# A change to a kernel

A Trainium2 kernel in raw Bass. Each change is traced through the code before it is run; then its result is given, and at the end why.

## The inputs

From the reference program:

~~~python
kernel_name = 'mk_flamingo_gated_d4_seqx_r8_242e2e'
~~~

The reference program's inputs, by name, type and shape:

~~~text
x: float32 [16, 64, 128]
ctx_1024: float32 [16, 64, 128]
fside_Bx16_0: float32 [16, 16]
mask_Bx1xSxS2_ff0: float32 [16, 1, 64, 64]
g_xattn: float32 [4]
g_ffn: float32 [4]
L0_xattn_Wq: float32 [128, 128]
L0_xattn_bq: float32 [128]
L0_xattn_Wk: float32 [128, 128]
L0_xattn_bk: float32 [128]
L0_xattn_Wv: float32 [128, 128]
L0_xattn_bv: float32 [128]
L0_ffn_W1: float32 [512, 128]
L0_ffn_b1: float32 [512]
L0_ffn_W2: float32 [128, 512]
L0_ffn_b2: float32 [128]
L0_ffn_scale: float32 []
L1_xattn_ln1_w: float32 [128]
L1_xattn_ln1_b: float32 [128]
L1_xattn_ln2_w: float32 [128]
L1_xattn_ln2_b: float32 [128]
L1_xattn_Wq: float32 [128, 1024]
L1_xattn_Wkv: float32 [128, 2048]
L1_xattn_Wout: float32 [1024, 128]
L1_ffn_clip_x: float32 [1]
L1_ffn_clip_down: float32 [1]
L1_ffn_w_gate: float32 [352, 128]
L1_ffn_w_up: float32 [352, 128]
L1_ffn_w_down: float32 [128, 352]
L2_xattn_wo_w: float32 [128, 128]
L2_xattn_wo_b: float32 [128]
L2_ffn_router_w: float32 [8, 128]
L2_ffn_gate_w: float32 [8, 352, 128]
L2_ffn_up_w: float32 [8, 352, 128]
L2_ffn_down_w: float32 [8, 128, 352]
L3_xattn_W_Q: float32 [128, 128]
L3_xattn_b_Q: float32 [128]
L3_xattn_W_K: float32 [128, 128]
L3_xattn_b_K: float32 [128]
L3_xattn_W_V: float32 [128, 128]
L3_xattn_b_V: float32 [128]
L3_xattn_W_O: float32 [128, 128]
L3_xattn_b_O: float32 [128]
L3_ffn_w1: float32 [8, 128, 512]
L3_ffn_b1: float32 [8, 512]
L3_ffn_w2: float32 [8, 512, 128]
L3_ffn_b2: float32 [8, 128]
L3_ffn_wr: float32 [128, 8]
L3_ffn_br: float32 [8]
~~~

## The kernel

This version passes the check below. Parts that the changes do not touch are left out, as marked.

~~~python
from contextlib import ExitStack
import concourse.bass as bass
# ... lines 3 to 8 stand in the diff
RMAX = bass.bass_isa.ReduceOp.max
P = 128
B, S = 16, 64
NT = B * S // P
NTOK = B * S
NG, GT = 2, 512
TPG = GT // P
HP, NH = 8, 16
DK = P // NH
D1 = 64
INNER = NH * D1
EPS = 1e-5
QMAX = 127.0
# ... lines 22 to 29 stand in the diff
    shape = list(a.shape)
    shape[axis] = n
    return a.to_broadcast(shape)
def wait_past(eng, sem, n):
    if not isinstance(n, int) or n > 0:
        eng.wait_ge(sem, n)
def within(i):
    return not isinstance(i, int) or 0 <= i < NT
class Chain:
    def __init__(self, eng, sem, base=0):
        self.eng, self.sem, self.n, self.base = eng, sem, 0, base
    def __call__(self, ins):
        self.n += 1
# ... lines 43 to 49 stand in the diff
    with ExitStack() as ctx:
        def sb(name, shape, dt=F32):
            return ctx.enter_context(nc.sbuf_tensor(name, shape, dt))
        def ps(name, shape, dt=F32):
            return ctx.enter_context(nc.psum_tensor(name, shape, dt))
        def sem(name):
            return ctx.enter_context(nc.semaphore(name))
        X = sb("X", [P, NT, P])
        C = sb("C", [P, NT, P])
        ctxT = sb("ctxT", [P, NTOK])
        packed = sb("packed", [P, sum(n for _, n in PACK)])
        place, at = {}, 0
# ... lines 62 to 68 stand in the diff
        TG = sb("TG", [P, 8])
        stats = sb("stats", [P, NT, 6])
# ... lines 71 to 78 left out
        XN = sb("XN", [P, NT, P])
        XNT = sb("XNT", [P, NTOK])
        CT = sb("CT", [P, NTOK])
        wkv0 = sb("wkv0", [P, 2 * P])
        bkv0 = sb("bkv0", [P, 2 * P])
# ... lines 84 to 93 stand in the diff
        wo2 = sb("wo2", [P, P])
        bo2 = sb("bo2", [1, P])
# ... lines 96 to 104 left out
        b2_3 = sb("b2_3", [NE, P])
        QT = sb("QT", [P, HP * P])
        KALL = sb("KALL", [P, HP * P])
        KM = sb("KM", [P, 2, 2048])
# ... lines 109 to 121 left out
        SQ = KM[:, 0, :].rearrange("p (t n) -> p t n", t=NT)
        nt = sb("nt", [P, NT * 32])
        ss = sb("ss", [P, NT * 32])
# ... lines 125 to 131 stand in the diff
        GM = KM[:, 0, :].rearrange("p (c n) -> p c n", n=NTOK)
        FM = sb("FM", [P, FF // 2, P])
# ... lines 134 to 150 left out
        SIL = sb("SIL", [P, 2, GT])
        TMP = sb("TMP", [P, NTOK])
        lg = sb("lg", [P, NT, NE])
        l1st = sb("l1st", [P, NT])
        eq = sb("eq", [P, NT, NE])
# ... lines 156 to 165 stand in the diff
        pD = ps("pD", [P, GT])
        pE = ps("pE", [P, GT])
        pT = pE[:].bitcast(BF16)
        ld_x, ld_c, ld_c0, ld_ctx, ld_l0, ld_l0f, ld_l1, ld_l1f, ld_l2, ld_l3 = [
            sem("ld_" + n) for n in ("x", "context", "consts", "ctx", "l0", "l0f", "l1", "l1f", "l2", "l3")]
        cst = sem("cst")
        zeroed = sem("zeroed")
        tg_ready = sem("tg_ready")
        ln_bn, ln_ch, ln_var, ln_rstd, ln_xn, ln_tr, ln_T = [
            sem("ln_" + n) for n in ("bn", "ch", "var", "rstd", "xn", "tr", "T")]
        dch, ach = sem("dve_chain"), sem("act_chain")
        pch = sem("pool_chain")
        a0 = {n: sem("a0_" + n) for n in ("kv", "kvc", "sq", "ss", "rn", "kvn", "outer", "kvm", "q", "qc", "o", "x")}
        f0 = {n: sem("f0_" + n) for n in ("fac", "ones", "p", "pm", "e", "em", "h", "gelu", "g", "gm", "b2", "o", "x")}
        a1 = {n: sem("a1_" + n) for n in ("q", "qmul", "qadd", "k", "kc", "v", "vc", "ct", "s", "sub", "exp", "ch",
                                          "norm", "tr", "et", "av", "ot", "o", "x")}
        f1 = {n: sem("f1_" + n) for n in ("wb", "wt", "wtc", "sd", "sb", "so", "amax", "all", "ex", "xq", "xt", "xtc",
# ... lines 183 to 198 stand in the diff
                sp.dma_start(dst, A[name]).then_inc(s, 16)
            load(ctxT[:], "ctxT", ld_ctx)
# ... lines 201 to 213 left out
            sp.wait_ge(zeroed, 1)
# ... lines 215 to 219 left out
            for dst, name in ((wo2, "wo2"), (bo2, "bo2"), (amask, "amask"), (rt2, "rt2")):
                load(dst[:], name, ld_l2)
# ... lines 222 to 257 stand in the diff
                    pool.wait_ge(cst, 2)
                pool.tensor_tensor(rstd[:], var[:], mhalf[:, 0:NT], ALU.pow).then_inc(ln_rstd, 1)
# ... lines 260 to 262 left out
            pool.memset(KM[:, 0, :], 0.0).then_inc(zeroed, 1)
            ln(3)
            ln(4)
            def shift(i):
                for h in range(2):
# ... lines 268 to 272 left out
                    for hp in range(4):
                        sh = SH[:, 4 * h + hp, bass.ds(i * 2, 2)]
                        last = pool.tensor_tensor(qt[:, 2 * hp:2 * hp + 2, :], km[:, 2 * hp:2 * hp + 2, :],
# ... lines 276 to 292 left out
            def prep(a, i, k):
# ... lines 294 to 296 left out
                pool.tensor_tensor(KM[:, k, 0:512].rearrange("p (b r s) -> p b r s", b=2, r=4),
                                   bc(a["kall"][:, bass.ds(i * P, P)].rearrange("p (b s) -> p b s", b=2), 2, 4),
                                   bc(bc(qmask, 2, S), 1, 2), ALU.mult).then_inc(s["qk"], 1)
# ... lines 300 to 303 left out
            for n, a in enumerate(ATT):
# ... lines 305 to 312 left out
                with pool.Fori(1, NT // 2) as j:
# ... lines 314 to 319 stand in the diff
            act.wait_ge(ld_c0, 16)
            act.activation(TG[:], gates, ACT.Tanh).then_inc(tg_ready, 1)
            def turned(k, dst, w=None, b=None):
                t = turn_of(k)
                act.wait_ge(ln_tr, 2 * t + 1)
                if w is None:
                    act.copy(dst[:, 0:GT], pB[:, 0, :]).then_inc(ln_T, 1)
                else:
                    act.activation(dst[:, 0:GT], pB[:, 0, :], ACT.Identity, scale=w, bias=b).then_inc(ln_T, 1)
# ... lines 329 to 356 left out
            def keys(i):
                for h in range(2):
                    act.wait_ge(a1["k"], i * 2 + h + 1)
                    for x in range(2):
                        r = slice(64 * x, 64 * x + 64)
                        last = act.copy(km1[r, 4 * h:4 * h + 4, :, x, :],
                                        pB[r, h, :].rearrange("p (h b s) -> p h b s", h=4, b=2))
                    last.then_inc(a1["kc"], 1)
            def values(i):
                for b in range(2):
                    act.wait_ge(a1["v"], i * 2 + b + 1)
                    for x in range(2):
                        r = slice(64 * x, 64 * x + 64)
                        last = act.copy(vm1[r, b, :, 64 * x:64 * x + 64],
                                        pB[r, b, :].rearrange("p (h d) -> p h d", h=HP))
                    last.then_inc(a1["vc"], 1)
            def exps(i):
                act.wait_ge(a1["sub"], i + 1)
                act.activation(E[:], E[:], ACT.Exp, scale=float(D1) ** -0.5).then_inc(a1["exp"], 1)
            def weights(i):
# ... lines 377 to 383 stand in the diff
                    weights(i - 1)
# ... lines 385 to 395 left out
            act.activation(qs[:, 4:6], clips, ACT.Exp, scale=-1.0).then_inc(f1["ex"], 1)
            act.wait_ge(f1["xt"], 1)
            act.copy(XQT[:], pT).then_inc(f1["xtc"], 1)
# ... lines 399 to 406 left out
            for n, a in enumerate(ATT):
# ... lines 408 to 422 left out
                def etx(i):
                    for h in range(2):
                        act.wait_ge(s["tr"], i * 2 + h + 1)
                        act.copy(ET[:, 4 * h:4 * h + 4, :].rearrange("p h q -> p (h q)"), pC[:, h, :]).then_inc(s["et"], 1)
                def otx(i):
                    act.wait_ge(s["otr"], i + 1)
                    act.copy(OT[:, 0, :], pE[:, 0:P]).then_inc(s["ot"], 1)
# ... lines 430 to 438 left out
                with act.Fori(2, NT) as i:
                    step(i)
# ... lines 441 to 477 stand in the diff
            dve.wait_ge(ld_l0, 48)
            for t in range(NT):
                dve.wait_ge(a0["kv"], t + 1)
                dve.tensor_tensor(KV[:, t, :], (pA, pC)[t % 4 // 2][:, t % 2, 0:2 * P], bkv0[:], ALU.add
# ... lines 482 to 487 stand in the diff
                dve.bn_stats(stats[:, t, :], src[:, t, :]).then_inc(ln_bn, 1)
            def ln(k, src, dst, turned=None, w=None, b=None):
# ... lines 490 to 497 left out
                dve.tensor_tensor(var[:], m2[:], dd[:], ALU.add).then_inc(ln_var, 1)
# ... lines 499 to 547 left out
            for j, first in enumerate((1, 2, 9, 10)):
                last = dve.tensor_copy(FAC[:, j, :].rearrange("p (k b) -> p k b", k=4),
# ... lines 550 to 558 left out
            for c in range(FF):
                half = slice(64 * (c % 2), 64 * (c % 2) + 64)
                even = pD[half, P:2 * P].rearrange("p (t c) -> p c t", c=4)
                last = dve.tensor_tensor(FM[half, c // 2, :].rearrange("p (k t) -> p k t", k=4),
# ... lines 563 to 565 left out
            dve.tensor_tensor(X[:], X[:], bc(b2g[:], 1, NT), ALU.add).then_inc(f0["b2"], 1)
# ... lines 567 to 596 left out
            def queries(i):
                for h in range(2):
# ... lines 599 to 601 left out
                    for hp in range(4):
                        sl = slice(2 * hp, 2 * hp + 2)
                        last = dve.tensor_tensor(
# ... lines 605 to 669 left out
            dve.tensor_scalar(gsc[:], wsc[:, 0:6], qs[:, 2:3], None, ALU.mult).then_inc(f1["all"], 1)
            for n in range(NG * 3):
# ... lines 672 to 679 left out
                last = dve.tensor_reduce(hmx[:, n:n + 1], hf, AXX, ALU.max, apply_absolute_value=True)
# ... lines 681 to 698 left out
            for n, a in enumerate(ATT):
# ... lines 700 to 704 left out
                for q in range(4):
                    dve.wait_ge(s["v"], q + 1)
                    src = (pD[:], pC[:, 0, :], pC[:, 1, :], pD[:])[q]
                    for w in range(2):
                        last = dve.tensor_scalar(
# ... lines 710 to 727 left out
                def subtract(i):
# ... lines 729 to 745 left out
                def residualx(i):
                    dve.wait_ge(s["o"], i + 1)
                    xt = X[:, i, :]
# ... lines 749 to 772 left out
                with dve.Fori(2, NT) as i:
# ... lines 774 to 840 stand in the diff
                return pe.matmul(o, l, r, start=start, stop=stop, skip_group_check=True)
            def turn(k, src):
                for t in range(NT):
                    pe.wait_ge(ln_xn, NT * k + t + 1)
# ... lines 845 to 874 left out
            for t in range(NT):
                if t % 4 == 0:
                    pe.wait_ge(a0["qc"], t // 4 + 1)
                for b in range(2):
                    c0 = t * P + b * 64
# ... lines 880 to 894 left out
            def hidden(n):
                g, c = n // FF, n % FF
                wait_past(pe, f0["gelu"], n - 1)
                sl = slice(g * GT, g * GT + GT)
                mm(pA[:, n % 2, :], w1_0[:, c * P:c * P + P], XNT[:, sl], stop=False)
                mm(pA[:, n % 2, :], EM[:, c, :], PM[:, sl], start=False).then_inc(f0["h"], 1)
            hidden(0)
            for n in range(NG * FF):
# ... lines 903 to 905 left out
                if n % 2:
                    pe.wait_ge(f0["gelu"], n + 1)
                    wait_past(pe, f0["gm"], n // 2 - 1)
                    sl = slice(g * GT, g * GT + GT)
# ... lines 910 to 977 left out
            def transpose(i):
                pe.wait_ge(a1["norm"], i + 1)
                wait_past(pe, a1["ot"], i * 2)
                for hp in range(HP):
                    ins = pe.transpose(pC[:, hp // 4, (hp % 4) * P:(hp % 4) * P + P], ev1[:, hp, :], ident)
                    if hp % 4 == 3:
                        ins.then_inc(a1["tr"], 1)
# ... lines 985 to 993 left out
            def output(i):
                pe.wait_ge(a1["ot"], i * 2 + 2)
                wait_past(pe, a1["x"], i)
                for hp in range(HP):
                    ins = mm(pD[:, 0:P], OT[:, hp, :], wo1[:, hp, :], start=(hp == 0), stop=(hp == HP - 1))
                ins.then_inc(a1["o"], 1)
# ... lines 1000 to 1025 left out
            for n in range(NG * 3):
                g, c = n // 3, n % 3
                wait_past(pe, f1["h"], n - 1)
                sl = slice(g * GT, g * GT + GT)
# ... lines 1030 to 1038 left out
            for n, a in enumerate(ATT):
# ... lines 1040 to 1044 left out
                else:
                    pe.wait_ge(ld_l3, 128)
                    for g in range(NG):
                        mm(pA[:, g, :], wqk3[:, 0, :], XNT[:, g * GT:g * GT + GT]).then_inc(s["qkv"], 1)
                        mm(pB[:, g, :], wqk3[:, 1, :], ctxT[:, g * GT:g * GT + GT]).then_inc(s["qkv"], 1)
# ... lines 1050 to 1060 left out
                    ins.then_inc(s["v"], 1)
                ev = E[:].rearrange("p (h x) s -> p h (x s)", x=2)
# ... lines 1063 to 1071 stand in the diff
                def turn_output(i):
                    pe.wait_ge(s["on"], i + 1)
                    wait_past(pe, s["ot"], i)
                    pe.transpose(pE[:, 0:P], O[:].rearrange("p h d -> p (h d)"), ident).then_inc(s["otr"], 1)
                def transpose(i):
                    pe.wait_ge(s["exp"], i + 1)
                    wait_past(pe, s["on"], i)
                    wait_past(pe, s["et"], i * 2)
                    for hp in range(HP):
                        ins = pe.transpose(pC[:, hp // 4, (hp % 4) * P:(hp % 4) * P + P], ev[:, hp, :], ident)
                        if hp % 4 == 3:
                            ins.then_inc(s["tr"], 1)
                def output(i):
                    pe.wait_ge(s["ot"], i + 1)
                    wait_past(pe, s["x"], i * (2 if n == 0 else 1))
                    if n == 0:
                        mm(pD[:, 0:P], ones[0:1, :], a["bo"][:], stop=False)
                    mm(pD[:, 0:P], OT[:, 0, :], a["wo"][:], start=(n == 1)).then_inc(s["o"], 1)
# ... lines 1090 to 1110 left out
                with pe.Fori(1, NT // 2) as j:
                    step(j * 2, 0)
# ... lines 1113 to 1120 stand in the diff
                    o = pC[:, 0, t * NE:t * NE + NE]
# ... lines 1122 to 1176 stand in the diff
    from concourse.bass_utils import run_bass_kernel_spmd as run
    v = {k: np.asarray(a) for k, a in inputs.items()}
# ... lines 1179 to 1184 stand in the diff
    small = {
        "ident": np.eye(P, dtype=np.float32),
# ... lines 1187 to 1191 left out
        "qmask": (part[:, None] % 32 // DK == np.arange(4)[None, :]).astype(np.float32),
        "gates": np.broadcast_to(np.stack([v["g_xattn"], v["g_ffn"]], 1).reshape(1, 8), (P, 8)),
# ... lines 1194 to 1199 stand in the diff
        "x": tiles(v["x"]), "ctx": tiles(v["ctx_1024"]), "ctxT": lay(v["ctx_1024"].reshape(NTOK, P).T),
        "tokmask": (part[:, None] % B == tok[None, :] // S).astype(np.float32),
# ... lines 1202 to 1211 left out
        "wg_a": lay(v["L1_ffn_w_gate"][:256].reshape(2, P, P).transpose(1, 0, 2)), "wg_b": lay(v["L1_ffn_w_gate"][256:]),
        "wu_a": lay(v["L1_ffn_w_up"][:256].reshape(2, P, P).transpose(1, 0, 2)), "wu_b": lay(v["L1_ffn_w_up"][256:]),
# ... lines 1214 to 1227 stand in the diff
    out = nc.dram_tensor("out", (B, S, P), F32, kind="ExternalOutput").ap()
    flamingo(nc, A, out)
    r = run(nc, [{"in_" + k: a for k, a in L.items()}], core_ids=[0])
    return r.results[0]["out"]
~~~

## The check

Each version is built for the chip and then run in the instruction-level simulator with its race detector on. The run must end, and the outputs must be finite and agree with the reference within bounds. A version can fail by a data race, a semaphore race, a deadlock, NaN or inf, wrong values, a read of memory that it has not written, or a refusal by the build. The simulator fills memory that was never written with NaN and refuses most reads of bytes that still belong to an earlier tile.

## Change 1, to the kernel above

~~~diff
--- before.py
+++ after.py
@@ -3,6 +3,8 @@
 from concourse import mybir
 F32 = mybir.dt.float32
 BF16 = mybir.dt.bfloat16
+U32 = mybir.dt.uint32
+I32 = mybir.dt.int32
 ALU = mybir.AluOpType
 ACT = mybir.ActivationFunctionType
 AXX = mybir.AxisListType.X
@@ -22,8 +24,10 @@
 ROUND = 1.5 * 2.0 ** 23
 NE = 8
 I2, I3 = 352, 512
-CH2 = [(0, 128), (128, 128), (256, 96)]
-CH3 = [(c * 128, 128) for c in range(4)]
+NSLOT = NT + NE - 1
+FIRST = 3
+EXP2 = (2 * 3 * P, 3 * P)
+EXP3 = (4 * P + 4, 4 * P)
 FF = 4
 def bc(ap, axis, n):
     a = ap.unsqueeze(axis)
@@ -43,7 +47,7 @@
         ins.then_inc(self.sem, 1)
         self.eng.wait_ge(self.sem, self.n + self.base)
 PACK = [("ident", P), ("bdiag", P), ("hmask", NH), ("par", 2), ("erank", NE), ("gates", 8), ("lnw", 4), ("bq0", 1),
-        ("bqk3", 2), ("clips", 2), ("lscale", 1), ("kmask", 4), ("qmask", 4)]
+        ("bqk3", 2), ("clips", 2), ("lscale", 1), ("kmask", 4), ("qmask", 4), ("before", P), ("tileno", NSLOT)]
 LNS = ["ctx", "l0x", "l0f", "l1a", "l1b", "l1f", "l2x", "l2f", "l3x", "l3f"]
 TURNED = [n for n in LNS if n not in ("l1a", "l1f")]
 def flamingo(nc, A, out):
@@ -62,7 +66,7 @@
         for name, n in PACK:
             place[name] = packed[:, at:at + n]
             at += n
-        ident, bdiag, hmask, par, erank, gates, lnw, bq0, bqk3, clips, lscale, kmask, qmask = [place[n] for n, _ in PACK]
+        ident, bdiag, hmask, par, erank, gates, lnw, bq0, bqk3, clips, lscale, kmask, qmask, before, tileno = [place[n] for n, _ in PACK]
         identb = sb("identb", [P, P], BF16)
         tokmask = sb("tokmask", [P, NTOK])
         ones = sb("ones", [P, P])
@@ -84,10 +88,11 @@
         wq0 = sb("wq0", [P, P])
         w1_0 = sb("w1_0", [P, FF * P])
         w2_0 = sb("w2_0", [P, FF, P])
-        wq1 = sb("wq1", [P, INNER])
-        wk1 = sb("wk1", [P, INNER])
-        wv1 = sb("wv1", [P, 2, INNER // 2])
-        wo1 = sb("wo1", [P, HP, P])
+        WALL = sb("WALL", [P, NE * sum(EXP2)])
+        wq1 = WALL[:, 0:INNER]
+        wk1 = WALL[:, INNER:2 * INNER]
+        wv1 = WALL[:, 2 * INNER:3 * INNER].rearrange("p (x n) -> p x n", x=2)
+        wo1 = WALL[:, 3 * INNER:4 * INNER].rearrange("p (h n) -> p h n", h=HP)
         SH = sb("SH", [P, HP, B])
         SC = sb("SC", [P, HP, B])
         WR = sb("WR", [P, 9, P])
@@ -125,7 +130,7 @@
         rn = sb("rn", [P, NT * 32])
         KVM = VALL[:].rearrange("p b h n -> p (b h n)")[:, 0:NT * 2 * P].rearrange("p (t b n) -> p t b n", t=NT, b=2)
         gdiag = sb("gdiag", [P, P])
-        HT = sb("HT", [P, FF, NTOK])
+        HT = WALL[:, 4 * INNER:4 * INNER + FF * NTOK].rearrange("p (c n) -> p c n", c=FF)
         FAC = sb("FAC", [P, 4, 64])
         PM = sb("PM", [65, NTOK])
         EM = sb("EM", [65, 4, P])
@@ -156,10 +161,23 @@
         mg = sb("mg", [P, NT, NE])
         gate3 = sb("gate3", [P, NT])
         mgT = CT[0:NE, :]
-        HB = HT[:, 0:2, :].rearrange("p a (b n) -> p (a b) n", n=GT)
-        wA = [sb(f"wA{k}", [P, 2 * I2]) for k in range(2)]
-        wB = [sb(f"wB{k}", [P, 4]) for k in range(2)]
-        wD = [sb(f"wD{k}", [P, 4, P]) for k in range(2)]
+        ends = sb("ends", [P, 3, 4 + NE])
+        count = sb("count", [P, NE])
+        starts = sb("starts", [P, NE])
+        slotf = sb("slotf", [P, NT])
+        slot = sb("slot", [P, NT], U32)
+        past = sb("past", [P, NSLOT, NE])
+        tef = sb("tef", [P, NSLOT])
+        te = sb("te", [P, NSLOT], I32)
+        flat = KM[:].rearrange("p a n -> p (a n)")
+        XS = flat[:, 0:2 * P].rearrange("p (r d) -> p r d", r=2)
+        HB = flat[:, 2 * P:2 * P + 2 * GT].rearrange("p (r n) -> p r n", r=2)
+        XST = sb("XST", [P, 2, P])
+        YS = sb("YS", [P, 2, P])
+        WST = sb("WST", [P, 2, sum(EXP2)])
+        zeros = WST[:, 0, 0:NT * P]
+        xslots = nc.dram_tensor("xslots", (NSLOT * P, P), F32, kind="Internal").ap()
+        yslots = nc.dram_tensor("yslots", (NSLOT * P, P), F32, kind="Internal").ap()
         pAB = ps("pAB", [P, 4, GT])
         pA, pB = pAB[:, 0:2, :], pAB[:, 2:4, :]
         pC = ps("pC", [P, 2, GT])
@@ -183,16 +201,20 @@
                                           "gu", "silu", "h", "hamax", "hall", "hq", "o", "x")}
         names = ["v", "vc", "qk", "vs", "s", "sub", "exp", "ch", "rc", "tr", "et", "av", "on", "otr", "ot", "o", "x"]
         ax = [{n: sem(f"a{k}_" + n) for n in names + more} for k, more in ((2, ["vones", "read"]), (3, ["qkv", "qkvc"]))]
-        names = ["lg", "mg", "w0", "w1", "up", "act", "dn", "acc"]
-        fx = [{n: sem(f"f{k}_" + n) for n in names + more}
-              for k, more in ((2, ["h"]), (3, ["d", "ex", "mt", "mtc", "b", "b2"]))]
+        fx = {n: sem("fx_" + n) for n in (
+            "blank",
+            "lg", "eq", "slot", "te",
+            "d", "ex", "mg", "mt", "mtc", "b", "b2",
+            "sent", "x0", "x1", "all",
+            "tr", "xt", "wa", "wd", "up", "act", "h", "dn", "yc",
+            "y0", "y1", "g0", "g1", "acc")}
         stored = sem("stored")
         block = ctx.enter_context(nc.Block())
         def turn_of(k):
             return TURNED.index(LNS[k])
         ATT = [dict(s=ax[0], qall=XNT, kall=ctxT, wo=wo2, bo=bo2, scale=1.0, masked=True, free="read"),
                dict(s=ax[1], qall=QT, kall=KALL, wo=wo3, bo=bo3, scale=float(DK) ** -0.5, masked=False, free="sub")]
-        MOE = [dict(s=fx[0], chunks=CH2, tg=5), dict(s=fx[1], chunks=CH3, tg=7)]
+        MOE = [dict(cols=EXP2, nch=3), dict(cols=EXP3, nch=4)]
         @block.sync
         def _(sp):
             def load(dst, name, s):
@@ -222,36 +244,51 @@
             for dst, name in ((wqk3, "wqk3"), (wv3, "wv3"), (bv3, "bv3"), (wo3, "wo3"), (bo3, "bo3"),
                               (rt3, "rt3"), (br3, "br3"), (b2_3, "b2_3")):
                 load(dst[:], name, ld_l3)
-            def expert2(e, k):
-                w = fx[0][f"w{k}"]
-                sp.dma_start(wA[k][:, 0:I2], A["gw2"][e, :, :]).then_inc(w, 16)
-                sp.dma_start(wA[k][:, I2:2 * I2], A["uw2"][e, :, :]).then_inc(w, 16)
-                sp.dma_start(wD[k][:, 0:2, :], A["dw2"][e, 0:256, :].rearrange("(c p) n -> p c n", p=P)).then_inc(w, 16)
-                sp.dma_start(wD[k][0:96, 2, :], A["dw2"][e, 256:I2, :]).then_inc(w, 16)
-            def expert3(e, k):
-                w = fx[1][f"w{k}"]
-                sp.dma_start(wA[k][:, 0:I3], A["w13"][e, :, :]).then_inc(w, 16)
-                sp.dma_start(wB[k][:], A["b1_3"][e, :, :]).then_inc(w, 16)
-                sp.dma_start(wD[k][:, :, :], A["w23"][e, :, :].rearrange("(c p) n -> p c n", p=P)).then_inc(w, 16)
-            for fetch, s, units in ((expert2, fx[0], NG * 3), (expert3, fx[1], NG * 4)):
-                if s is fx[1]:
-                    sp.wait_ge(fx[0]["dn"], NE * NG * 3)
-                fetch(0, 0)
-                fetch(1, 1)
-                with sp.Fori(1, NE // 2) as j:
-                    for k in range(2):
-                        sp.wait_ge(s["dn"], j * (2 * units) - units * (1 - k))
-                        fetch(j * 2 + k, k)
+            sp.wait_ge(zeroed, 3)
+            sp.dma_start(xslots[0:NTOK, :].rearrange("(p k) d -> p (k d)", p=P), zeros).then_inc(fx["blank"], 16)
+            rest = NSLOT - NT
+            sp.dma_start(xslots[NTOK:, :].rearrange("(p k) d -> p (k d)", p=P), zeros[:, 0:rest * P]).then_inc(fx["blank"], 16)
+            for n, name in enumerate(("w2all", "w3all")):
+                if n == 0:
+                    sp.wait_ge(f1["o"], 2)
+                else:
+                    sp.wait_ge(fx["wd"], NSLOT)
+                width = NE * sum(MOE[n]["cols"])
+                sp.dma_start(WALL[:, 0:width], A[name]).then_inc(fx["all"], 16)
+                def fetch(k, r):
+                    wait_past(sp, fx["tr"], k + (n * NSLOT - 1))
+                    sp.dma_start(XS[:, r, :], xslots[bass.ds(k * P, P), :]).then_inc(fx[f"x{r}"], 16)
+                def send(k, r):
+                    sp.wait_ge(fx["yc"], k + (n * NSLOT + 1))
+                    sp.dma_start(yslots[bass.ds(k * P, P), :], YS[:, r, :]).then_inc(fx[f"y{r}"], 16)
+                def round_of(k, r):
+                    if not isinstance(k, int) or k + 3 < NSLOT:
+                        fetch(k + 3, 1 - r)
+                    if not isinstance(k, int) or k > 0:
+                        send(k - 1, 1 - r)
+                sp.wait_ge(fx["sent"], (n + 1) * NT * 16)
+                for k in range(3):
+                    fetch(k, k % 2)
+                for k in range(FIRST):
+                    round_of(k, k % 2)
+                with sp.Fori(0, (NSLOT - FIRST) // 2 - 2) as j:
+                    for i in range(2):
+                        round_of(j * 2 + (FIRST + i), (FIRST + i) % 2)
+                for k in range(NSLOT - 4, NSLOT):
+                    round_of(k, k % 2)
+                send(NSLOT - 1, (NSLOT - 1) % 2)
             out_v = out.rearrange("b s d -> (b s) d").rearrange("(t p) d -> p t d", p=P)
-            sp.wait_ge(fx[1]["acc"], NE * NG)
-            sp.dma_start(out_v, X[:]).then_inc(stored, 16)
-            sp.wait_ge(stored, 16)
+            for g in range(NG):
+                sp.wait_ge(fx["acc"], NG + g + 1)
+                sp.dma_start(out_v[:, TPG * g:TPG * g + TPG, :], X[:, TPG * g:TPG * g + TPG, :]).then_inc(stored, 16)
+            sp.wait_ge(stored, NG * 16)
         @block.gpsimd
         def _(pool):
             pool.memset(ones[:], 1.0).then_inc(cst, 1)
             pool.memset(mhalf[:], -0.5).then_inc(cst, 1)
             pool.memset(WR[:], 0.0).then_inc(zeroed, 1)
             pool.memset(VM[:], 0.0).then_inc(zeroed, 1)
+            pool.memset(zeros, 0.0).then_inc(zeroed, 1)
             def ln(k):
                 pool.wait_ge(ln_var, k + 1)
                 if k == 0:
@@ -314,6 +351,34 @@
                     for k in range(2):
                         prep(a, j * 2 + k, k)
                 ln(7 + 2 * n)
+                if n == 0:
+                    pool.wait_ge(fx["blank"], 32)
+                pool.wait_ge(ln_xn, NT * (8 + 2 * n))
+                pool.wait_ge(fx["slot"], n + 1)
+                for t in range(NT):
+                    pool.indirect_dma_start(xslots, bass.IndirectOffsetOnAxis(slot[:, t:t + 1], 0), XN[:, t, :], None
+                                            ).then_inc(fx["sent"], 16)
+                pool.wait_ge(fx["te"], n + 1)
+                pool.wait_ge(fx["all"], 16 * (n + 1))
+                first, second = MOE[n]["cols"]
+                wide = first + second
+                def weights(k, r):
+                    e = pool.value_load(te[0:1, bass.ds(k, 1)], min_val=0, max_val=NE - 1)
+                    wait_past(pool, fx["act"], k + (n * NSLOT - 1))
+                    pool.tensor_copy(WST[:, r, 0:first], WALL[:, bass.ds(e * wide, first)]).then_inc(fx["wa"], 1)
+                    wait_past(pool, fx["dn"], k + (n * NSLOT - 1))
+                    pool.tensor_copy(WST[:, r, first:wide], WALL[:, bass.ds(e * wide + first, second)]
+                                     ).then_inc(fx["wd"], 1)
+                for k in range(FIRST):
+                    weights(k, k % 2)
+                with pool.Fori(0, (NSLOT - FIRST) // 2) as j:
+                    for i in range(2):
+                        weights(j * 2 + (FIRST + i), (FIRST + i) % 2)
+                pool.wait_ge(fx["y0"], (n + 1) * 16 * ((NSLOT + 1) // 2))
+                pool.wait_ge(fx["y1"], (n + 1) * 16 * (NSLOT // 2))
+                for t in range(NT):
+                    pool.indirect_dma_start(XN[:, t, :], None, yslots, bass.IndirectOffsetOnAxis(slot[:, t:t + 1], 0)
+                                            ).then_inc(fx[f"g{t // TPG}"], 16)
         @block.scalar
         def _(act):
             act.preload_act_table(ACT.Exp)
@@ -377,7 +442,7 @@
                 for h in range(2):
                     act.wait_ge(a1["tr"], i * 2 + h + 1)
                     act.copy(ET[:, 4 * h:4 * h + 4, :].rearrange("p h q -> p (h q)"), pC[:, h, :]).then_inc(a1["et"], 1)
-            act.wait_ge(zeroed, 3)
+            act.wait_ge(zeroed, 4)
             def step(i):
                 if within(i - 1):
                     values(i - 1)
@@ -441,37 +506,32 @@
                 step(NT)
                 step(NT + 1)
                 m = MOE[n]
-                s = m["s"]
                 turned(7 + 2 * n, XNT)
                 if n == 0:
                     act.preload_act_table(ACT.Silu)
                 else:
-                    act.wait_ge(s["d"], 1)
-                    act.activation(gate3[:], gate3[:], ACT.Exp).then_inc(s["ex"], 1)
-                    act.wait_ge(s["mt"], 1)
-                    act.copy(mgT[:, 0:GT], pC[0:NE, 0, :]).then_inc(s["mtc"], 1)
-                    act.copy(mgT[:, GT:], pC[0:NE, 1, :]).then_inc(s["mtc"], 1)
+                    act.wait_ge(fx["d"], 1)
+                    act.activation(gate3[:], gate3[:], ACT.Exp).then_inc(fx["ex"], 1)
+                    act.wait_ge(fx["mt"], 1)
+                    act.copy(mgT[:, 0:GT], pC[0:NE, 0, :]).then_inc(fx["mtc"], 1)
+                    act.copy(mgT[:, GT:], pC[0:NE, 1, :]).then_inc(fx["mtc"], 1)
                     act.preload_act_table(ACT.Gelu)
-                nch = len(m["chunks"])
-                units = 2 * NG * nch
-                def experts(j):
-                    for u in range(units):
-                        c = u % nch
-                        w = m["chunks"][c][1]
-                        act.wait_ge(s["up"], j * units + u + 1)
-                        if n == 0:
-                            if u >= 2:
-                                act.wait_ge(s["h"], j * units + u - 1)
-                            act.activation(SIL[0:w, u % 2, :], pA[0:w, u % 2, :], ACT.Silu).then_inc(s["act"], 1)
-                        else:
-                            src = (pA, pB)[u % 4 // 2][:, u % 2, :]
-                            if u >= 4:
-                                act.wait_ge(s["dn"], j * units + u - 3)
-                            b1 = wB[u // (NG * nch)][:, c:c + 1]
-                            act.activation(HB[:, u % 4, :], src, ACT.Gelu, bias=b1).then_inc(s["act"], 1)
-                experts(0)
-                with act.Fori(1, NE // 2) as j:
-                    experts(j)
+                def hidden(k, r):
+                    act.wait_ge(fx["up"], k + (n * NSLOT + 1))
+                    if n == 0:
+                        wait_past(act, fx["h"], k - 1)
+                        act.activation(SIL[:, r, 0:3 * P], pA[:, r, 0:3 * P], ACT.Silu).then_inc(fx["act"], 1)
+                    else:
+                        wait_past(act, fx["dn"], k + (NSLOT - 1))
+                        for c in range(4):
+                            last = act.activation(HB[:, r, c * P:c * P + P], pA[:, r, c * P:c * P + P], ACT.Gelu,
+                                                  bias=WST[:, r, 4 * P + c:4 * P + c + 1])
+                        last.then_inc(fx["act"], 1)
+                for k in range(FIRST):
+                    hidden(k, k % 2)
+                with act.Fori(0, (NSLOT - FIRST) // 2) as j:
+                    for i in range(2):
+                        hidden(j * 2 + (FIRST + i), (FIRST + i) % 2)
         @block.vector
         def _(dve):
             link = Chain(dve, dch)
@@ -482,6 +542,7 @@
                                   ).then_inc(a0["kvc"], 1)
             dve.wait_ge(ld_c0, 16)
             dve.tensor_copy(identb[:], ident)
+            link(dve.memset(ends[:], 0.0))
             dve.wait_ge(tg_ready, 1)
             link(dve.tensor_scalar(gdiag[:], bdiag, TG[:, 0:1], None, ALU.mult))
             def stat(t, src):
@@ -774,67 +835,86 @@
                     step(i)
                 step(NT)
                 step(NT + 1)
-                m = MOE[n]
-                s = m["s"]
                 ln(7 + 2 * n, X, XN, XNT)
-                dve.wait_ge(s["lg"], 1)
+                dve.wait_ge(fx["lg"], 2 * n + 1)
                 link(dve.tensor_copy(lg[:].rearrange("p t e -> p (t e)"), pC[:, 0, 0:NT * NE]))
                 link(dve.tensor_reduce(l1st[:], lg[:], AXX, ALU.max))
                 link(dve.tensor_tensor(eq[:], lg[:], bc(l1st[:], 2, NE), ALU.is_equal))
                 link(dve.tensor_tensor(eq[:], eq[:], bc(erank, 1, NT), ALU.mult))
                 link(dve.tensor_reduce(gate3[:], eq[:], AXX, ALU.max))
-                link(dve.tensor_tensor(eq[:], eq[:], bc(gate3[:], 2, NE), ALU.is_equal))
-                if n == 0:
-                    dve.tensor_scalar(mg[:], eq[:], TG[:, 5:6], None, ALU.mult).then_inc(s["mg"], 1)
-                else:
+                dve.tensor_tensor(eq[:], eq[:], bc(gate3[:], 2, NE), ALU.is_equal).then_inc(fx["eq"], 1)
+                dve.wait_ge(fx["eq"], n + 1)
+                if n == 1:
                     link(dve.tensor_scalar(mg[:], eq[:], -3e38, None, ALU.mult))
                     link(dve.tensor_tensor(mg[:], mg[:], lg[:], ALU.add))
                     link(dve.tensor_reduce(gate3[:], mg[:], AXX, ALU.max))
-                    dve.tensor_tensor(gate3[:], gate3[:], l1st[:], ALU.subtract).then_inc(s["d"], 1)
-                    dve.wait_ge(s["ex"], 1)
+                    dve.tensor_tensor(gate3[:], gate3[:], l1st[:], ALU.subtract).then_inc(fx["d"], 1)
+                dve.wait_ge(fx["lg"], 2 * n + 2)
+                ranks = pC[:, 1, 0:NT * NE].rearrange("p (t e) -> p t e", e=NE)
+                link(dve.tensor_scalar(count[:], pC[:, 1, NT * NE:(NT + 1) * NE], 1.0 / P, (P / 2 - 0.5) / P,
+                                       ALU.mult, ALU.add))
+                link(dve.tensor_scalar(ends[:, 0, 4:], count[:], ROUND, -ROUND, ALU.add, ALU.add))
+                link(dve.tensor_tensor(ends[:, 1, 4:], ends[:, 0, 4:], ends[:, 0, 3:3 + NE], ALU.add))
+                link(dve.tensor_tensor(ends[:, 2, 4:], ends[:, 1, 4:], ends[:, 1, 2:2 + NE], ALU.add))
+                link(dve.tensor_tensor(ends[:, 1, 4:], ends[:, 2, 4:], ends[:, 2, 0:NE], ALU.add))
+                link(dve.tensor_tensor(starts[:], ends[:, 1, 4:], ends[:, 0, 4:], ALU.subtract))
+                link(dve.scalar_tensor_tensor(mg[:], bc(starts[:], 1, NT), float(P), ranks, ALU.mult, ALU.add))
+                link(dve.tensor_tensor(mg[:], mg[:], eq[:], ALU.mult))
+                link(dve.tensor_reduce(slotf[:], mg[:], AXX, ALU.add))
+                dve.tensor_copy(slot[:], slotf[:]).then_inc(fx["slot"], 1)
+                link(dve.tensor_tensor(past[:], bc(ends[:, 1, 4:], 1, NSLOT), bc(tileno, 2, NE), ALU.is_le))
+                link(dve.tensor_reduce(tef[:], past[:], AXX, ALU.add))
+                dve.tensor_scalar(te[:], tef[:], NE - 1.0, None, ALU.min).then_inc(fx["te"], 1)
+                if n == 1:
+                    dve.wait_ge(fx["ex"], 1)
                     link(dve.tensor_scalar(gate3[:], gate3[:], 1.0, None, ALU.add))
                     link(dve.reciprocal(gate3[:], gate3[:]))
                     link(dve.tensor_scalar(gate3[:], gate3[:], TG[:, 7:8], None, ALU.mult))
-                    dve.tensor_tensor(mg[:], eq[:], bc(gate3[:], 2, NE), ALU.mult).then_inc(s["mg"], 1)
+                    dve.tensor_tensor(mg[:], eq[:], bc(gate3[:], 2, NE), ALU.mult).then_inc(fx["mg"], 1)
                     for g in range(NG):
-                        dve.wait_ge(s["b"], g + 1)
+                        dve.wait_ge(fx["b"], g + 1)
                         xg = X[:, TPG * g:TPG * g + TPG, :].rearrange("p t d -> p (t d)")
-                        dve.tensor_tensor(xg, pD[:] if g == 0 else pC[:, 0, :], xg, ALU.add).then_inc(s["b2"], 1)
-                    dve.wait_ge(s["b2"], 2)
-                dve.wait_ge(s["mg"], 1)
-                nch = len(m["chunks"])
-                units = 2 * NG * nch
-                def experts(j):
-                    for u in range(units):
-                        ee, g, c = u // (NG * nch), u // nch % NG, u % nch
-                        w = m["chunks"][c][1]
-                        if n == 0:
-                            dve.wait_ge(s["act"], j * units + u + 1)
-                            if u >= 2:
-                                dve.wait_ge(s["dn"], j * units + u - 1)
-                            dve.tensor_tensor(HB[0:w, u % 2, :], pB[0:w, u % 2, :], SIL[0:w, u % 2, :], ALU.mult
-                                              ).then_inc(s["h"], 1)
-                        if u % nch == 0 and u > 0:
-                            gather(j, u - nch)
-                    gather(j, units - nch)
-                def gather(j, u):
-                    ee, g = u // (NG * nch), u // nch % NG
-                    dve.wait_ge(s["dn"], j * units + u + nch)
-                    if not (isinstance(j, int) and ee == 0):
-                        dve.wait_ge(s["acc"], j * 4 + ee * 2 + g - 1)
-                    for t in range(TPG):
-                        tt = g * TPG + t
-                        xt = X[:, tt, :]
-                        gt = mg[:].rearrange("p t e -> p (t e)")[:, bass.ds(j * 2 + (tt * NE + ee), 1)]
-                        last = dve.scalar_tensor_tensor(xt, pC[:, g, t * P:t * P + P], gt, xt, ALU.mult, ALU.add)
-                    last.then_inc(s["acc"], 1)
-                experts(0)
-                with dve.Fori(1, NE // 2) as j:
-                    experts(j)
-                dve.wait_ge(s["acc"], NE * NG)
-                if n == 0:
-                    for t in range(NT):
-                        stat(t, X)
+                        dve.tensor_tensor(xg, (pD, pE)[g][:], xg, ALU.add).then_inc(fx["b2"], 1)
+                    dve.wait_ge(fx["b2"], 2)
+                def slots(k, r):
+                    dve.wait_ge(fx["tr"], k + (n * NSLOT + 1))
+                    wait_past(dve, fx["up"], k + (n * NSLOT - 1))
+                    dve.tensor_copy(XST[:, r, :], (pD, pE)[r][:, 0:P]).then_inc(fx["xt"], 1)
+                def product(k, r):
+                    dve.wait_ge(fx["act"], k + (n * NSLOT + 1))
+                    wait_past(dve, fx["dn"], k + (n * NSLOT - 1))
+                    dve.tensor_tensor(HB[:, r, 0:3 * P], pB[:, r, 0:3 * P], SIL[:, r, 0:3 * P], ALU.mult
+                                      ).then_inc(fx["h"], 1)
+                def output(k, r):
+                    dve.wait_ge(fx["dn"], k + (n * NSLOT + 1))
+                    wait_past(dve, fx[f"y{r}"], k * 8 + (16 * n * (NSLOT // 2 + 1 - r) - 8 * r))
+                    dve.tensor_copy(YS[:, r, :], pC[:, r, 0:P]).then_inc(fx["yc"], 1)
+                def round_of(k, r):
+                    if not isinstance(k, int) or k + 1 < NSLOT:
+                        slots(k + 1, 1 - r)
+                    if n == 0:
+                        product(k, r)
+                    if not isinstance(k, int) or k > 0:
+                        output(k - 1, 1 - r)
+                slots(0, 0)
+                for k in range(FIRST):
+                    round_of(k, k % 2)
+                with dve.Fori(0, (NSLOT - FIRST) // 2 - 1) as j:
+                    for i in range(2):
+                        round_of(j * 2 + (FIRST + i), (FIRST + i) % 2)
+                for k in range(NSLOT - 2, NSLOT):
+                    round_of(k, k % 2)
+                output(NSLOT - 1, (NSLOT - 1) % 2)
+                for g in range(NG):
+                    dve.wait_ge(fx[f"g{g}"], (n + 1) * 16 * TPG)
+                    for t in range(TPG * g, TPG * g + TPG):
+                        gt = TG[:, 5:6] if n == 0 else gate3[:, t:t + 1]
+                        last = dve.scalar_tensor_tensor(X[:, t, :], XN[:, t, :], gt, X[:, t, :], ALU.mult, ALU.add)
+                    last.then_inc(fx["acc"], 1)
+                    if n == 0:
+                        dve.wait_ge(fx["acc"], g + 1)
+                        for t in range(TPG * g, TPG * g + TPG):
+                            stat(t, X)
         @block.tensor
         def _(pe):
             def mm(o, l, r, start=True, stop=True):
@@ -1063,9 +1143,9 @@
                 def score(i, k):
                     pe.wait_ge(s["qk"], i + 1)
                     wait_past(pe, s[a["free"]], i)
-                    for b in range(2):
-                        for q in range(4):
-                            rows = slice(32 * q, 32 * q + 32)
+                    for q in range(4):
+                        rows = slice(32 * q, 32 * q + 32)
+                        for b in range(2):
                             ins = mm(pAB[64 * b:64 * b + 64, q, 0:256], QS[rows, k, 64 * b:64 * b + 64],
                                      KM[rows, k, b * 256:b * 256 + 256])
                     ins.then_inc(s["s"], 1)
@@ -1113,8 +1193,6 @@
                     step(j * 2 + 1, 1)
                 step(NT, 0)
                 step(NT + 1, 1)
-                m = MOE[n]
-                s = m["s"]
                 turn(7 + 2 * n, XN)
                 turned(7 + 2 * n)
                 for t in range(NT):
@@ -1122,55 +1200,67 @@
                     ins = mm(o, XNT[:, t * P:t * P + P], (rt2 if n == 0 else rt3)[:], stop=(n == 0))
                     if n == 1:
                         ins = mm(o, ones[0:1, :], br3[:], start=False)
-                ins.then_inc(s["lg"], 1)
-                pe.wait_ge(s["mg"], 1)
+                ins.then_inc(fx["lg"], 1)
+                pe.wait_ge(fx["eq"], n + 1)
+                ranks = pC[:, 1, 0:(NT + 1) * NE].rearrange("p (t e) -> p t e", e=NE)
+                mm(ranks[:, 0:NT, :], before, eq[:], stop=False)
+                for t in range(NT):
+                    ins = mm(ranks[:, t + 1:, :], ones[:], bc(eq[:, t, :], 1, NT - t), start=False, stop=(t == NT - 1))
+                ins.then_inc(fx["lg"], 1)
                 if n == 1:
+                    pe.wait_ge(fx["mg"], 1)
                     for t in range(NT):
                         ins = pe.transpose(pC[0:NE, t // 4, (t % 4) * P:(t % 4) * P + P], mg[:, t, :], ident)
-                    ins.then_inc(s["mt"], 1)
-                    pe.wait_ge(s["mtc"], 2)
+                    ins.then_inc(fx["mt"], 1)
+                    pe.wait_ge(fx["mtc"], 2)
                     for t in range(NT):
-                        o = (pD[:] if t < 4 else pC[:, 0, :])[:, (t % 4) * P:(t % 4) * P + P]
+                        o = (pD, pE)[t // 4][:, (t % 4) * P:(t % 4) * P + P]
                         ins = mm(o, mgT[:, t * P:t * P + P], b2_3[:])
                         if t % 4 == 3:
-                            ins.then_inc(s["b"], 1)
-                nch = len(m["chunks"])
-                units = 2 * NG * nch
-                depth = 2 if n == 0 else 4
-                def up(j, u):
-                    ee, g, c = u // (NG * nch), u // nch % NG, u % nch
-                    c0, w = m["chunks"][c]
-                    if u % (NG * nch) == 0:
-                        pe.wait_ge(s[f"w{ee}"], (j + 1) * (64 if n == 0 else 48))
-                    sl = slice(g * GT, g * GT + GT)
-                    if u >= depth:
-                        pe.wait_ge(s["h"] if n == 0 else s["act"], j * units + u - depth + 1)
+                            ins.then_inc(fx["b"], 1)
+                    pe.wait_ge(fx["b2"], 2)
+                nch = MOE[n]["nch"]
+                arrivals = ((NSLOT + 1) // 2, NSLOT // 2)
+                first = MOE[n]["cols"][0]
+                def slots(k, r):
+                    pe.wait_ge(fx[f"x{r}"], k * 8 + (16 - 8 * r + 16 * n * arrivals[r]))
+                    wait_past(pe, fx["xt"], k + (n * NSLOT - 1))
+                    pe.transpose((pD, pE)[r][:, 0:P], XS[:, r, :], ident).then_inc(fx["tr"], 1)
+                def up(k, r):
+                    pe.wait_ge(fx["xt"], k + (n * NSLOT + 1))
+                    pe.wait_ge(fx["wa"], k + (n * NSLOT + 1))
                     if n == 0:
-                        mm(pA[0:w, u % 2, :], wA[ee][:, c0:c0 + w], XNT[:, sl])
-                        mm(pB[0:w, u % 2, :], wA[ee][:, I2 + c0:I2 + c0 + w], XNT[:, sl]).then_inc(s["up"], 1)
+                        wait_past(pe, fx["h"], k - 1)
                     else:
-                        mm((pA, pB)[u % 4 // 2][:, u % 2, :], wA[ee][:, c0:c0 + w], XNT[:, sl]).then_inc(s["up"], 1)
-                def down(j, u):
-                    ee, g, c = u // (NG * nch), u // nch % NG, u % nch
-                    w = m["chunks"][c][1]
-                    if c == 0 and not (isinstance(j, int) and ee == 0):
-                        pe.wait_ge(s["acc"], j * 4 + ee * 2 + g - 1)
-                    if n == 1 and c == 0 and isinstance(j, int) and ee == 0 and g == 0:
-                        pe.wait_ge(s["b2"], 2)
-                    pe.wait_ge(s["h"] if n == 0 else s["act"], j * units + u + 1)
-                    for t in range(TPG):
-                        ins = mm(pC[:, g, t * P:t * P + P], HB[0:w, u % depth, t * P:t * P + P], wD[ee][0:w, c, :],
-                                 start=(c == 0 and t == 0), stop=(c == nch - 1))
-                    ins.then_inc(s["dn"], 1)
-                def experts(j):
-                    up(j, 0)
-                    for u in range(units):
-                        if u + 1 < units:
-                            up(j, u + 1)
-                        down(j, u)
-                experts(0)
-                with pe.Fori(1, NE // 2) as j:
-                    experts(j)
+                        wait_past(pe, fx["act"], k + (NSLOT - 1))
+                    for a in range(2 - n):
+                        for c in range(nch):
+                            ins = mm((pA, pB)[a][:, r, c * P:c * P + P],
+                                     WST[:, r, (a * nch + c) * P:(a * nch + c) * P + P], XST[:, r, :])
+                    ins.then_inc(fx["up"], 1)
+                def down(k, r):
+                    pe.wait_ge(fx["act"] if n == 1 else fx["h"], k + (n * NSLOT + 1))
+                    pe.wait_ge(fx["wd"], k + (n * NSLOT + 1))
+                    wait_past(pe, fx["yc"], k + (n * NSLOT - 1))
+                    for c in range(nch):
+                        w = WST[:, r, first + c * P:first + c * P + P]
+                        ins = mm(pC[:, r, 0:P], HB[:, r, c * P:c * P + P], w, start=(c == 0), stop=(c == nch - 1))
+                    ins.then_inc(fx["dn"], 1)
+                def round_of(k, r):
+                    up(k, r)
+                    if not isinstance(k, int) or k + 1 < NSLOT:
+                        slots(k + 1, 1 - r)
+                    if not isinstance(k, int) or k > 0:
+                        down(k - 1, 1 - r)
+                slots(0, 0)
+                for k in range(FIRST):
+                    round_of(k, k % 2)
+                with pe.Fori(0, (NSLOT - FIRST) // 2 - 1) as j:
+                    for i in range(2):
+                        round_of(j * 2 + (FIRST + i), (FIRST + i) % 2)
+                for k in range(NSLOT - 2, NSLOT):
+                    round_of(k, k % 2)
+                down(NSLOT - 1, (NSLOT - 1) % 2)
 def kernel(**inputs):
     import numpy as np
     import concourse.bacc as bacc
@@ -1179,6 +1269,14 @@
     lay = np.ascontiguousarray
     def tiles(a):
         return lay(a.reshape(NT, P, -1).transpose(1, 0, 2))
+    def padded(a, axis):
+        shape = list(a.shape)
+        shape[axis] = 3 * P - I2
+        return np.concatenate([a, np.zeros(shape, np.float32)], axis)
+    def chunks(a):
+        return a.reshape(NE, -1, P, P).transpose(0, 2, 1, 3).reshape(NE, P, -1)
+    def experts(a):
+        return lay(a.transpose(1, 0, 2).reshape(P, -1))
     part = np.arange(P)
     tok = np.arange(NTOK)
     side = v["fside_Bx16_0"].T.reshape(HP, 2, B).transpose(1, 0, 2)
@@ -1194,6 +1292,8 @@
         "lnw": np.stack([v["L1_xattn_ln1_w"], v["L1_xattn_ln1_b"], v["L1_xattn_ln2_w"], v["L1_xattn_ln2_b"]], 1),
         "bq0": v["L0_xattn_bq"][:, None], "bqk3": np.stack([v["L3_xattn_b_Q"], v["L3_xattn_b_K"]], 1),
         "clips": np.broadcast_to(np.concatenate([v["L1_ffn_clip_x"], v["L1_ffn_clip_down"]])[None], (P, 2)),
+        "before": (part[:, None] < part[None, :]).astype(np.float32),
+        "tileno": np.broadcast_to(np.arange(NSLOT, dtype=np.float32), (P, NSLOT)),
         "lscale": np.broadcast_to(v["L0_ffn_scale"].reshape(1, 1), (P, 1)),
     }
     L = {
@@ -1214,14 +1314,16 @@
         "wd": lay(v["L1_ffn_w_down"]),
         "wo2": lay(v["L2_xattn_wo_w"].T), "bo2": lay(v["L2_xattn_wo_b"][None]),
         "amask": tiles(v["mask_Bx1xSxS2_ff0"]), "rt2": lay(v["L2_ffn_router_w"].T),
-        "gw2": lay(v["L2_ffn_gate_w"].transpose(0, 2, 1)), "uw2": lay(v["L2_ffn_up_w"].transpose(0, 2, 1)),
-        "dw2": lay(v["L2_ffn_down_w"].transpose(0, 2, 1)),
+        "w2all": experts(np.concatenate([padded(v["L2_ffn_gate_w"].transpose(0, 2, 1), 2),
+                                         padded(v["L2_ffn_up_w"].transpose(0, 2, 1), 2),
+                                         chunks(padded(v["L2_ffn_down_w"].transpose(0, 2, 1), 1))], 2)),
         "wqk3": lay(np.stack([v["L3_xattn_W_Q"], v["L3_xattn_W_K"]], 1)),
         "wv3": lay(v["L3_xattn_W_V"]), "bv3": lay(v["L3_xattn_b_V"][None]),
         "wo3": lay(v["L3_xattn_W_O"]), "bo3": lay(np.broadcast_to(v["L3_xattn_b_O"][None], (P, P))),
         "rt3": lay(v["L3_ffn_wr"]), "br3": lay(v["L3_ffn_br"][None]),
-        "b1_3": lay(v["L3_ffn_b1"].reshape(NE, 4, P).transpose(0, 2, 1)), "b2_3": lay(v["L3_ffn_b2"]),
-        "w13": lay(v["L3_ffn_w1"]), "w23": lay(v["L3_ffn_w2"]),
+        "w3all": experts(np.concatenate([v["L3_ffn_w1"], v["L3_ffn_b1"].reshape(NE, 4, P).transpose(0, 2, 1),
+                                         chunks(v["L3_ffn_w2"])], 2)),
+        "b2_3": lay(v["L3_ffn_b2"]),
     }
     nc = bacc.Bacc("TRN2", target_bir_lowering=False, num_devices=1)
     A = {k: nc.dram_tensor("in_" + k, a.shape, F32, kind="ExternalInput").ap() for k, a in L.items()}
~~~

### Trace

1. Hunks in order. Constants: NSLOT = 15, FIRST = 3, EXP2 = (768, 384), EXP3 = (516, 512). PACK gains `before` and `tileno`. `wq1`, `wk1`, `wv1`, `wo1` and `HT` become views of `WALL`. `ends` to `WST` are new; `XS` and `HB` are views of `KM`; `xslots` and `yslots` are in DRAM. The two fx dicts become one. Sync blanks `xslots`, loads `WALL`, fetches and sends slots, and stores in two parts. Pool adds a memset, a scatter, weight copies and a gather. `act.wait_ge(zeroed, 4)`. Act gets `hidden`. DVE gets an `ends` memset, slot arithmetic, `slots`/`product`/`output` and the final add. PE reorders the score loops and gains rank matmuls and slot rounds. The host packs `w2all` and `w3all`.

2. Sizes. `WALL` has 8·1152 = 9216 columns. The old weights end at 4096 and `HT` at 8192, so both fit without overlap. Layer 3 needs 8·1028 = 8224. `zeros` takes 1024 of the 1152 columns of `WST[:, 0]`. `HB` ends at 256+1024 = 1280 of 4096 in `KM`. Bytes added are about 36864+9216+2048+1.4K; removed are 16384+16384+9760. Growth is about 7 KiB, and the full total cannot be formed because many allocations are left out. Semaphores: fx goes from 23 to 30; the visible total is near 160 of the 256 on the core, of which some are reserved.

3. Host layout. The gate is padded 352→384 on axis 2, and up likewise. Down is padded on axis 1 and `chunks` gives [8,128,384]. Together that is 1152 columns per expert, and `experts` puts partitions first. In `w3all`, 512+4+512 = 1028, with the bias at column 512, which is `4 * P + c`. Padded hidden columns give silu(0)·0 = 0 and meet zero down rows. All consistent.

4. Is the old data in `WALL` finished when it is overwritten? Sync waits `f1["o"], 2`. The lines that increment `f1["o"]` are left out, so its total cannot be confirmed; NG = 2 fits one increment per group. The second load waits `fx["wd"], NSLOT`: all 15 copies by Pool are complete. The `all` thresholds are 16 and 32.

5. Zeroing. Pool memsets WR, VM, `zeros`, then KM, so the counts are 1, 2, 3, 4. Sync waits 3 before it reads `zeros`; Act's 4 now covers KM. The blank DMAs write rows 0..1023 (8 per partition) and 1024..1919 (7 per partition). Pool waits `blank` 32 before both the scatter and the first weight copy into `WST`. Every `xslots` row is therefore written before a fetch; in layer 3 unused rows hold finite old data.

6. Rank matmuls. `mm(ranks[:, 0:NT, :], before, eq[:])` starts bank 1 of pC and clears its bits. t=0 writes tiles 1..8 with start=False: 1..7 add and tile 8 overwrites, since its bits are clear. The Trainium skill's PSUM page gives just that rule for a clear bit. t=7 writes tile 8 only, shape [P,1,8] on both sides. `before[k,m] = k<m` yields an exclusive rank, and tile 8 the totals.

7. Slot arithmetic. count = total/128 + 63.5/128. Total 0 rounds to 0, 1 gives 0.504→1, 128 gives 1.496→1, 129 gives 1.504→2. The prefix steps look back 1, 2 and 4 columns; `link(dve.memset(ends[:], 0.0))` supplies the four zero columns. At most 15 tiles are used, as ceilings over 8 experts of 1024 tokens sum to no more than 15. `past` counts ends ≤ tile number, which is the expert; unused tiles are clamped to 7. The maximum slot is below 1920, exact in fp32. `scalar_tensor_tensor` has one PSUM input. The chained steps wait through `link`, and `eq` has its own wait.

8. Loop coverage. Sync: 0..2, then four trips give 3..10, then 11..14; the fetches reach 14 at k=11. Pool and Act: 3 plus 12 slots. DVE and PE: 0..2, 3..12, 13, 14, then a final output or down. Parity: FIRST+i gives r=1,0 and k=3,4. Correct.

9. XS. `fetch(k)` waits tr ≥ k−1 (layer 2), so slot k−2 has been transposed. PE waits for x0: k=0→16, k=2→32; x1: k=1→16, k=3→32. In layer 3, x0 starts at 16+128 and x1 at 8+8+112 = 128. Can two DMAs fill one x count? fetch(k+2) follows tr of slot k, which followed the full x count, so no. Does the layer 3 wait `tr >= 14` at k=0 leave slot 14 unread? The preceding `sent` wait of 256 follows Pool's y0/y1 waits, which follow every layer 2 `dn`; closed.

10. Weights. `weights(k)` waits act ≥ k−1, so up(k−2) and, in layer 3, the bias reads are done; the second part waits dn ≥ k−1. At the layer change Pool has waited y0=128 and y1=112, covering all PE reads. The largest read end is 7·1152+1152 = 9216, in bounds.

11. Output. YS at k=2 waits y0 ≥ 16; k=3 waits y1 ≥ 24−8 = 16. Layer 3 starts at 128 and 112. Pool's totals 8·16 and 7·16 match the sends.

12. PSUM. `slots` alternates pD and pE and waits xt ≥ k−1. `up` uses bank r of pA and pB after h or act reached slot k−2. `down` waits yc for k−2. Readers and PE are never in one bank together. Layer 3's biases use pD and pE, and `pe.wait_ge(fx["b2"], 2)` precedes slots(0). Transposes of `mg` into pC bank 1 follow `mg`, which DVE increments after reading the ranks.

13. Deadlock? Round 0: PE needs x0, DVE xt, Pool wa(0). Round 1: slots(2) needs fetch(2), which needs tr 1; down(0) needs h 1 and wd 1. Middle round k=6: up(6) needs wa(6), behind wd(5), which needs dn 4, i.e. down(3), from PE round 4. DVE output(5) needs send(3), in sync round 4, whose fetch(7) needs tr 6, from PE round 4. Last: down(14) needs h 15 and wd 15, and send(14) needs yc 15. No cycle.

14. `XN`. Scatters read it; gathers overwrite it after y0/y1, hence after `sent` 128, so reads are complete. Eight scatters share `sent` but only the total is waited. Rows are unique across tokens. DMAs on one queue are not ordered with each other per the DMA page, but these name disjoint bytes. `slot` is rewritten only after DVE's g0/g1 waits, and `te` after Pool's reads.

15. `KM`. Layer 2's XS and HB follow the attention through ln_xn and `sent`. Layer 3's `prep` writes KM on Pool after the y waits, so no XS or HB reader is left. `yslots` writes of layer 3 follow the layer 2 gathers via DVE's g waits and ln_xn 80.

16. Score reorder: row tile q still writes only bank q, the two b halves are different column quadrants, and the TensorE page has matmuls completing in order, so the last increment stands. Final add: acc reaches 2, then 4; sync waits 3 and 4 for disjoint halves of X, and `stored` 32. Stats are issued once per tile after acc.

17. No fault appears on the printed lines. The riskiest new access is the `WALL` load over old layer 1 data, ordered by `sp.wait_ge(f1["o"], 2)`, whose count is not printed; next is Pool's reuse of `WST` and `KM` across layers, closed by the `y0`/`y1` waits. SBUF space remains unproved. The forecast is a pass.

Verdict before the run: it passes the check (chance of passing: 77 in 100).

### Result

The version passed the check.

## Why change 1 passed

A near version read memory that it had not written, or went out of bounds:

~~~text
RuntimeError: Attempt to read data for sbuf tensor ends (id: 92) accessed memory that's partially uninitialized
~~~

From that version to this one:

~~~diff
--- before.py
+++ after.py
@@ -543,4 +543,5 @@
             dve.wait_ge(ld_c0, 16)
             dve.tensor_copy(identb[:], ident)
+            link(dve.memset(ends[:], 0.0))
             dve.wait_ge(tg_ready, 1)
             link(dve.tensor_scalar(gdiag[:], bdiag, TG[:, 0:1], None, ALU.mult))
~~~

The shifted adds that turn tile counts into running ends could most easily have broken. `ends` is `[P, 3, 4 + NE]`, and the later writes to it all start at column 4. The reads reach lower: `ends[:, 0, 3:3 + NE]` takes column 3, `ends[:, 1, 2:2 + NE]` takes columns 2 and 3, and `ends[:, 2, 0:NE]` takes columns 0 to 3. Only `link(dve.memset(ends[:], 0.0))` writes those columns. It stands before both layers, `link` waits for it, and nothing overwrites the pads, so layer 3 finds zeros too.

The near version differs by that one line. Its message names `ends` as "partially uninitialized", which fits: columns 4 to 11 are written and the pads are not. The first read to fail is likely the one at column 3, since the message names no instruction. The deciding rule is the check's own: memory never written holds NaN, and a version can fail by a read of it, as here by these adds' reads of the pads. On a chip the pads would hold leftover bytes, and wrong ends could give wrong experts and slots (not run).

The trace in hindsight. The forecast was right. Step 7 decided it: it gave the look-backs of 1, 2 and 4 columns and named the memset that supplies the four zero columns, the line the near version lacks. Step 4 rested on left-out lines for the total of `f1["o"]`, and step 2 could not form the SBUF sum. The pass settles that the build found space, and that the simulator met no race in the `WALL` load over layer 1 data. It leaves chip timing open.

To carry over. When a prefix sum by shifted adds reads a padded buffer, list the lowest column of each read against the lowest column written, and find the line that fills the pads before the first read, once for all layers that reuse them.
